# A change to a kernel

A Trainium2 kernel in Tile. Each change is traced through the code before it is run; then its result is given, and at the end why.

## The inputs

From the reference program:

~~~python
kernel_name = 'mk_xattn_ffn_d2_seqx_r4_1a9d7b'
~~~

The reference program's inputs, by name, type and shape:

~~~text
x: float32 [4, 512, 512]
ctx_1024: float32 [4, 512, 256]
L0_xattn_in_proj_w: float32 [512, 256]
L0_xattn_conv_w: float32 [512, 4]
L0_xattn_conv_b: float32 [512]
L0_xattn_x_proj_w: float32 [48, 512]
L0_xattn_dt_proj_w: float32 [512, 16]
L0_xattn_dt_proj_b: float32 [512]
L0_xattn_A_log: float32 [512, 16]
L0_xattn_D: float32 [512]
L0_ffn_gate_weight: float32 [64, 512]
L0_ffn_gate_up_proj: float32 [64, 384, 512]
L0_ffn_down_proj: float32 [64, 512, 192]
L0_ffn_similarity: float32 [64, 64]
L1_xattn_Wq: float32 [512, 2048]
L1_xattn_Wk: float32 [256, 2048]
L1_xattn_Wv: float32 [256, 2048]
L1_xattn_Wo: float32 [2048, 512]
L1_xattn_gq: float32 [128]
L1_xattn_gk: float32 [128]
L1_ffn_w1: float32 [2048, 512]
L1_ffn_w2: float32 [512, 2048]
~~~

## The kernel

This version passes the check below. Parts that the changes do not touch are left out, as marked.

~~~python
from contextlib import ExitStack
import concourse.bass as bass
import concourse.tile as tile
from concourse import mybir
from concourse._compat import with_exitstack
from concourse.masks import make_identity
# ... lines 7 to 12 stand in the diff
AF = mybir.ActivationFunctionType
ALU = mybir.AluOpType
AX = mybir.AxisListType
PSUM = bass.MemoryType.PSUM
DRAM = bass.MemoryType.DRAM
P = 128
B, S, DM = 4, 512, 512
NT = B * S // P
NC = DM // P
# ... lines 22 to 25 left out
E, TOPK, SEL, FI = 64, 8, 4, 192
THRESH = 0.5
FL = FI - P
# ... lines 29 to 36 left out
NOV = (B * S * TOPK - (ROOM[-1] - P + 1)) // P
H, HD = 16, 128
HG = 4
KEYS_LATE = [(b, h) for b in (2, 3) for h in range(8, H)]
DH = 2048
RESET = 1e30
MAGIC = 12582912.0
class Common:
# ... lines 45 to 53 left out
    def gains(self, w):
        nc, pool = self.nc, self.pool
        g = pool.tile([HD, 2], F32, name="gains")
        nc.gpsimd.dma_start(g[:, 0:1], w["gq"])
        nc.gpsimd.dma_start(g[:, 1:2], w["gk"])
        self.gkq = pool.tile([HD, 1], F32, name="gkq")
        nc.gpsimd.tensor_tensor(self.gkq, g[:, 0:1], g[:, 1:2], ALU.mult)
        nc.gpsimd.tensor_scalar(self.gkq, self.gkq, HD ** -0.5, None, ALU.mult)
def rsqrt(nc, pool, out, v, tag):
    shape = list(out.shape)
    r = pool.tile(shape, F32, name=f"rs_r_{tag}", tag=f"rs_r_{tag}")
    t = pool.tile(shape, F32, name=f"rs_t_{tag}", tag=f"rs_t_{tag}")
    nc.scalar.activation(t, v, AF.Sqrt)
    nc.vector.reciprocal(r, t)
    nc.vector.tensor_tensor(t, r, r, ALU.mult)
    nc.vector.tensor_tensor(t, t, v, ALU.mult)
    nc.vector.tensor_scalar(t, t, -0.5, 1.5, ALU.mult, ALU.add)
    nc.vector.tensor_tensor(out, r, t, ALU.mult)
def layernorm_stats(nc, pool, xs, tag):
# ... lines 73 to 75 left out
        st = pool.tile([P, 6], F32, name=f"st_{tag}", tag=f"st_{tag}")
# ... lines 77 to 81 left out
    rsqrt(nc, pool, rstd, ve, tag)
# ... lines 83 to 95 left out
class Stats:
    def __init__(self, cm, x_all, pool, work):
        self.cm, self.x_all, self.work = cm, x_all, work
        self.all = [pool.tile([P, 2, 4], F32, name=f"s_all{i}") for i in range(NT // 2)]
        self.rstd, self.nmr = ([t[:, :, k] for t in self.all] for k in (2, 3))
    def pair(self, i):
# ... lines 102 to 109 left out
        gp.tensor_tensor(rstd, rstd, self.cm.half.to_broadcast([P, 2]), ALU.pow)
        gp.tensor_tensor(nmr, mv[:, :, 0], rstd, ALU.mult)
        gp.tensor_scalar(nmr, nmr, -1.0, None, ALU.mult)
class Gate:
    W = E + SEL
    def __init__(self, cm, x_all, w, dr, const, work, rows, turned, psum, stats):
        self.cm, self.x_all, self.dr, self.stats = cm, x_all, dr, stats
        self.work, self.rows, self.turned, self.psum = work, rows, turned, psum
# ... lines 118 to 123 left out
    def norm(self, t):
        nc = self.nc
        n, i = divmod(t, 2)
        xn = self.s[t] = self.rows.tile([P, DM], F32, name="g_xn")
        nc.scalar.activation(xn, self.x_all[:, t, :], AF.Identity,
                             bias=self.stats.nmr[n][:, i:i + 1],
                             scale=self.stats.rstd[n][:, i:i + 1])
        nc.sync.dma_start(self.dr["xn"][t * P:(t + 1) * P, :], xn)
    def turn(self, t):
        xn = self.s[t]
        pt = self.s[t] = self.turned.tile([P, NC, P], F32, name="g_pt", tag="pt")
        for c in range(NC):
            self.nc.tensor.transpose(pt[:, c, :], xn[:, c * P:(c + 1) * P], self.cm.ident)
    def take(self, t):
        if t % 2 == 0:
            self.s["xT"] = self.work.tile([P, NC, 2, P], F32, name="g_xT")
        self.nc.scalar.copy(self.s["xT"][:, :, t % 2, :], self.s.pop(t))
# ... lines 141 to 146 left out
    def turn_logits(self, t):
        nc = self.nc
        lT = self.work.tile([E, 2, P], F32, name="g_lT")
        nc.scalar.copy(lT, self.s.pop("plT").rearrange("e (a t) -> e a t", a=2))
# ... lines 151 to 153 left out
    def exps(self, t):
        nc, pl = self.nc, self.s.pop("pl")
        nmx = self.work.tile([P, 2], F32, name="g_nmx")
        nc.vector.tensor_reduce(nmx, pl, AX.X, ALU.max, negate=True)
        for a in range(2):
            z = self.s[t - 1 + a] = self.work.tile([P, 3, self.W], F32, name=f"g_z{a}")
            nc.gpsimd.memset(z[:, 0, E:], 2.0)
            nc.gpsimd.memset(z[:, 1, E:], 0.0)
            nc.scalar.activation(z[:, 0, 0:E], pl[:, a, :], AF.Exp, bias=nmx[:, a:a + 1])
# ... lines 163 to 175 left out
def ssm_phase(ctx, cm, x_all, w, kv, router_stats):
    tc, nc = cm.tc, cm.nc
    pool = {n: ctx.enter_context(tc.tile_pool(name=f"a_p{n}", bufs=n)) for n in (1, 2, 3, 4, 5)}
    cp = ctx.enter_context(tc.tile_pool(name="a_const", bufs=1))
    small = ctx.enter_context(tc.tile_pool(name="a_small", bufs=2))
    dp = ctx.enter_context(tc.tile_pool(name="a_dram", bufs=1, space=DRAM))
    ps = ctx.enter_context(tc.tile_pool(name="a_ps", bufs=1, space=PSUM))
    py = ctx.enter_context(tc.tile_pool(name="a_py", bufs=1, space=PSUM))
# ... lines 184 to 191 left out
    st = {}
    def load_ctx(b, again=False):
# ... lines 194 to 198 left out
        st[b] = dict(ctx=t, u=[], gz=[], delta=[], du=[], bb=[], cb=[],
                     mv=small.tile([P, NC, 2], F32, name="mv"))
    winT = cp.tile([P, KC, DM], F32, name="winT")
# ... lines 202 to 213 left out
    for at, rows_ in ((slice(0, DR), slice(0, DR)), (slice(R // 2, R), slice(DR, DR + 2 * DS))):
# ... lines 215 to 264 left out
        nc.scalar.activation(u, pin, AF.Identity, bias=vecs["conv_b"][:, c:c + 1],
                             scale=vecs["conv_w"][:, c, DC - 1:])
# ... lines 267 to 354 left out
    def values(b, n, Wv):
        g, kc = divmod(n, S // P)
        pv = pvs[b, n] = ps.tile([P, HG * HD], F32, name="pv")
        at = slice(kc * P, (kc + 1) * P)
        for k in range(KC):
            nc.tensor.matmul(pv, st[b]["ctx"][:, k, at], Wv[:, k, :], start=k == 0,
                             stop=k == KC - 1)
# ... lines 362 to 375 left out
    def decays(q, early=False):
        if q < len(seq) and q not in dAs:
# ... lines 378 to 380 left out
            for j in range(2):
                n = 2 * i + j
                nc.scalar.activation(dAs[q][:, j, :], st[b]["delta"][c], AF.Exp,
# ... lines 384 to 400 left out
    def sums(q):
# ... lines 402 to 411 left out
    def direct(b, c):
        st[b]["Du"] = pool[1].tile([P, S], F32, name="Du")
        nc.scalar.activation(st[b]["Du"], st[b]["u"][c], AF.Copy, scale=vecs["D"][:, c:c + 1])
# ... lines 415 to 420 left out
    def take_gate(b, c):
        s = st[b]
        s["gzT"] = pool[1].tile([P, NC, P], F32, name="gzT")
        nc.scalar.copy(s["gzT"], s["pgz"])
# ... lines 425 to 429 left out
    def ahead(b, s):
# ... lines 431 to 434 left out
        if s == 20 and b + 1 < B:
            load_ctx(b + 1)
        if s == 20 and b + 1 == B:
# ... lines 438 to 448 left out
    def ahead_ends(b, s):
        if s in (22, 28):
            decays((b - 1) * SL + s + 2, early=True)
        if 0 < s < 21:
            c, j = divmod(s - 1, 5)
# ... lines 454 to 462 left out
    keys = Keys(cm, w, kv, cm.k_small, lambda n: pool[1].tile([P, S], F32, name=f"k_{n}"),
# ... lines 464 to 476 left out
    for b in range(B - 1):
# ... lines 478 to 480 left out
    last_q = (B - 1) * SL
    for h in range(H):
# ... lines 483 to 516 left out
    for q, (b, c, i) in enumerate(seq):
        inputs(q + 2)
        ahead_of = b + 1 < B and q % 2 == 0 and q > 0
# ... lines 520 to 532 left out
        if q % SL == 8 and b + 1 < B:
# ... lines 534 to 543 left out
        if b + 1 < B:
# ... lines 545 to 549 left out
        if q % 2:
            values((b + 1) % B, q % SL // 2, wvs[q // 8])
        elif q > 0 and not ahead_of:
            take_values(*last)
        last = (b + 1) % B, q % SL // 2
        sums(q - 1)
# ... lines 556 to 560 left out
        if b + 1 < B:
# ... lines 562 to 565 left out
    sums(len(seq) - 1)
# ... lines 567 to 571 left out
    result(B - 1, NC - 1)
def bmid(ap, n):
    return ap.unsqueeze(1).to_broadcast([ap.shape[0], n, ap.shape[1]])
@with_exitstack
def moe_phase(ctx, cm, x_all, w, kv, dr, router_stats, out):
    tc, nc = cm.tc, cm.nc
    order = ctx.enter_context(ExitStack())
    order.enter_context(tc.manual_schedule())
    ssm_phase(cm, x_all, w, kv, router_stats)
    keep = ctx.enter_context(tc.tile_pool(name="b_keep", bufs=1))
    dp = ctx.enter_context(tc.tile_pool(name="b_dram", bufs=1, space=DRAM))
    y_dram = dp.tile([ROWS[E], DM], F32, name="y_dram")
# ... lines 584 to 591 stand in the diff
    tern = Ternary(cm, keep, w)
# ... lines 593 to 598 stand in the diff
            route(cm, x_all, w, dr, router_stats, r, more, late, keys, ex)
            ctx_k = ex.run(tern, more, late, keys, kv)
        order.close()
        many = nc.values_load(r["many"][0:1, 0:1], min_val=0, max_val=NOV)
        with tc.If(many > 0):
            rest(cm, x_all, w, dr["xn"], z_dram, r, many)
    with tc.manual_schedule():
        attend(cm, x_all, w, kv, y_dram, r["wk"], r["pos"], tern, late, ctx_k, keys.wk, out)
# ... lines 607 to 612 left out
def combine_slot(cm, pool, x_all, y_dram, wk, pos, t, k):
    nc = cm.nc
    yg = gather(nc, pool, "yg", DM, y_dram[:, :], pos[:, t, k:k + 1])
# ... lines 616 to 618 left out
def route(ctx, cm, x_all, w, dr, router_stats, r, more, late, keys, ex):
    tc, nc = cm.tc, cm.nc
    cp = ctx.enter_context(tc.tile_pool(name="r_const", bufs=1))
# ... lines 622 to 633 left out
    def iota(shape, name, pattern, mult=0, dtype=I32, long=False):
        t = late.tile(shape, dtype, name=name, tag="hq") if long else cp.tile(shape, dtype, name=name)
        gp.iota(t, pattern=pattern, base=0, channel_multiplier=mult)
        return t
    def cast(t, name, dtype=F32):
        f = c[name] = cp.tile(list(t.shape), dtype, name=name)
        act.copy(f, t)
# ... lines 641 to 650 left out
    def made(name, shape, pattern, mult=0, dtype=F32):
        casts.append((iota(shape, f"{name}_i", pattern, mult, long=name == "bias"), name, dtype))
# ... lines 653 to 657 left out
    def lanes():
        c["lanes"] = cp.tile([E, P], F16, name="lanes")
        act.copy(c["lanes"], c["lane"][0:E, :].to_broadcast([E, P]))
    def rows_16():
        c["col"] = iota([P, 3, E, 2], "col", [[1, 3], [16, E], [0, 2]], dtype=I16)
    def lanes_16():
        c["lin"] = iota([P, P, 2], "lin", [[1, P], [0, 2]], dtype=I16)
# ... lines 665 to 668 left out
    left = [(1, h) for h in list(range(H // 2, H)) + list(range(5, H // 2))]
    left += [(b, h) for b in (2, 3) for h in range(5, H // 2)]
    banks = dict(pk="k", kpss="k")
    def load_keys():
        gp.dma_start(k_ctx, w["ctxT"][:, S:2 * S].rearrange("(k p) s -> p k s", p=P))
        keys.load(H // 2, H, late, "hid", gp)
        keys.load(5, H // 2, more, "slot_tmp", gp)
        load_ctx(2, more, "wt")
# ... lines 677 to 681 left out
    def key_row(n):
        if n == "sq":
            return cp.tile([P, S], F32, name="k_sq")
        if not kTs:
            t = late.tile([P, 2, S], F32, name="k_kT", tag="hq")
# ... lines 687 to 697 left out
    m48 = r["m48"] = more.tile([P, NT, 2, E], F16, name="m48")
    mT = late.tile([E, NT, P], F16, name="mT", tag="Th")
# ... lines 700 to 702 left out
    def count(t):
# ... lines 704 to 707 left out
        h, i = divmod(t, HALF)
# ... lines 709 to 711 left out
    def take_mask(h):
        act.copy(mT[:, h * HALF:(h + 1) * HALF, :], c["mT", h])
    def mapping():
        def col(a, name):
# ... lines 716 to 718 left out
            vec.tensor_reduce(s, d, AX.X, ALU.add)
# ... lines 720 to 746 left out
        r["map"] = more.tile([E, E], F32, name="map")
        vec.tensor_copy(r["map"], c["map"])
    chosen = r["chosen"] = more.tile([P, NT, E], F16, name="chosen")
# ... lines 750 to 755 left out
    def add_half():
        with nc.allow_low_precision("whole numbers up to 8"):
            vec.tensor_reduce(half_sum, chosen[:, 0:HALF, :].rearrange("p t e -> p e t"), AX.X, ALU.add)
    def ranks(h):
# ... lines 760 to 762 left out
        pe.matmul(pr.rearrange(f), c["onesb"], c["bias"].rearrange(f), start=True, stop=False,
# ... lines 764 to 772 left out
    codes = r["codes"] = more.tile([P, NT, E], F32, name="codes")
    top = r["top"] = more.tile([P, NT, TOPK], F32, name="slot_codes")
    def code(h):
        at = slice(h * HALF, (h + 1) * HALF)
# ... lines 777 to 780 left out
    col = cp.tile([P, NT, TOPK], I16, name="slot_col")
    lin = cp.tile([P, NT, TOPK], I16, name="slot_lin")
    def decode(h):
        at = slice(h * HALF, (h + 1) * HALF)
        v = p2.tile([P, HALF, TOPK], I32, name="v")
        vec.tensor_scalar(v, top[:, at, :], -1.0, None, ALU.add)
        for out, op, by in ((col, ALU.arith_shift_right, 7), (lin, ALU.bitwise_and, P - 1)):
            t = p2.tile([P, HALF, TOPK], I32, name="v2")
            vec.tensor_scalar(t, v, by, None, op)
            vec.tensor_copy(out[:, at, :], t)
    def onehots(t):
        def equal(name, numbers, made, n):
            pool, tag = (p3, "g_xn") if name == "ol" else (p2, "g_xT")
            o = pool.tile([P, SL // 2, n, 2], F16, name=name, tag=tag)
            k = numbers[:, t, :].rearrange("p (a b) -> p a b", b=2).unsqueeze(2)
            vec.tensor_tensor(o, k.to_broadcast([P, SL // 2, n, 2]),
                              made.unsqueeze(1).to_broadcast([P, SL // 2, n, 2]), ALU.is_equal)
# ... lines 798 to 801 left out
        act.activation(ot, ol, AF.Copy, scale=c["tok"][:, t:t + 1])
# ... lines 803 to 814 left out
    def places():
# ... lines 816 to 821 left out
        ks = cp.tile([E, E], F32, name="keys")
# ... lines 823 to 826 left out
        c["at"] = cp.tile([E, E], F16, name="at")
        vec.tensor_scalar(c["at"], c["e"][0:E, :], place, None, ALU.is_equal)
# ... lines 829 to 833 left out
        vec.tensor_copy(r["widx"], rows)
# ... lines 835 to 845 left out
        vec.tensor_copy(r["tok"], pk)
# ... lines 847 to 943 left out
class Keys:
    KC = CTX // P
    KB = S // P
    def __init__(self, cm, w, kv, small, row, psum, ctx, direct=None):
        self.cm, self.nc, self.w, self.kv = cm, cm.nc, w, kv
        self.small, self.row, self.psum, self.ctx, self.direct = small, row, psum, ctx, direct
# ... lines 950 to 960 left out
        ctx, at = self.ctx(b)
# ... lines 962 to 966 left out
    def evict(self):
# ... lines 968 to 970 left out
        sq, kT = self.row("sq"), self.row("kT")
        self.nc.scalar.activation(sq, pk, AF.Square)
        self.nc.scalar.activation(kT, pk, AF.Copy, scale=self.cm.gkq)
        self.nc.sync.dma_start(self.kv["k"][b, h], kT)
        self.pk, self.sq = None, (b * H + h, sq)
    def squares(self):
        if self.sq is None:
            return
        i, sq = self.sq
# ... lines 980 to 983 left out
        self.sq, self.pss = None, (i, pss)
    def take(self):
# ... lines 986 to 988 left out
        if self.direct is None:
            ms = self.small.tile([P, self.KB], F32, name="k_ms")
        else:
            ms, self.direct = self.direct[:, 0:self.KB], self.direct[:, self.KB:]
        self.nc.scalar.activation(ms, pss, AF.Copy, bias=EPS, scale=1.0 / HD)
# ... lines 994 to 1002 left out
class Expert:
    def __init__(self, cm, wp, sp, yp, ps, pg, po, w, xn_dram):
        self.cm, self.nc = cm, cm.nc
        self.wp, self.sp, self.yp, self.ps, self.pg, self.po = wp, sp, yp, ps, pg, po
# ... lines 1007 to 1055 left out
    def down(self, s, outs):
        nc, n, h, wd, W = self.nc, s["n"], s["h"], s["wd"], DM // 2
        rows = [slice(j * P, j * P + m) for j, m in enumerate(n)]
        halves = slice(0, FL), slice(FL, P)
        narrow = len(n) == 3 and n[2] <= P // 2
        wide = n[:2] if narrow else n
        pos = [self.po.tile([P, DM], F32, name="po") for _ in n]
# ... lines 1063 to 1086 left out
class Experts:
    def __init__(self, cm, w, dr, y_dram, r, wp):
        self.cm, self.w, self.dr, self.y_dram, self.r, self.wp = cm, w, dr, y_dram, r, wp
        self.st = [{} for _ in range(E)]
# ... lines 1091 to 1102 left out
    def run_in(self, ctx, tern, more, late, keys, kv):
        cm, ex, st = self.cm, self.ex, self.st
        tc = cm.tc
        ex.sp = ctx.enter_context(tc.tile_pool(name="e_s", bufs=2))
        ex.yp = ctx.enter_context(tc.tile_pool(name="e_y", bufs=3))
        ex.ps = ctx.enter_context(tc.tile_pool(name="e_ps", bufs=2, space=PSUM))
        ex.pg = ctx.enter_context(tc.tile_pool(name="e_pg", bufs=3, space=PSUM))
        ex.po = ctx.enter_context(tc.tile_pool(name="e_po", bufs=3, space=PSUM))
        tp = ctx.enter_context(tc.tile_pool(name="e_t", bufs=2))
        ctx_k = late_contexts(keys, self.w, late)
        slots, norms = slot_tasks(cm, self.dr, kv, self.r, more, ex.ps)
# ... lines 1114 to 1116 left out
        held = []
# ... lines 1118 to 1147 left out
def slot_tasks(cm, dr, kv, r, pool, ps):
# ... lines 1149 to 1152 left out
    wt = r["weights"] = pool.tile([P, NT, E], F32, name="wt", tag="wt")
# ... lines 1154 to 1196 left out
    def weigh(n):
        if n == 0:
            vec.tensor_tensor(wt, wt, r["m48"][:, :, 0, :], ALU.mult)
        elif n == 1:
# ... lines 1201 to 1203 left out
            vec.reciprocal(s, s)
            vec.tensor_tensor(wt, wt, s.unsqueeze(2).to_broadcast([P, NT, E]), ALU.mult)
    def remap(q):
        at = slice(q * NC, (q + 1) * NC)
# ... lines 1208 to 1211 left out
        act.copy(wT, pt)
        def left():
# ... lines 1214 to 1216 left out
            act.copy(wt[:, at, :], pw)
# ... lines 1218 to 1230 left out
    def weight(k, n):
        if n == 0:
            vec.tensor_tensor(tmp, codes, top[:, :, k:k + 1].to_broadcast([P, NT, E]),
# ... lines 1234 to 1236 left out
        else:
            vec.tensor_reduce(r["wk"][:, :, k:k + 1], tmp, AX.X, ALU.add)
# ... lines 1239 to 1244 left out
    KB = S // P
    late = {b * H + h for b, h in KEYS_LATE}
    cols = []
    for k in range(B * H + 1):
        if k < B * H and k not in late:
            if not cols or cols[-1][1] < k * KB:
                cols.append([k * KB, k * KB])
            cols[-1][1] += KB
    n = sum(c1 - c0 for c0, c1 in cols)
    def key_norms(step):
        if step == 0:
            c["rk"] = pool.tile([P, n], F32, name="krk")
            at = 0
            for c0, c1 in cols:
                nc.sync.dma_start(c["rk"][:, at:at + c1 - c0], kv["ms"][:, c0:c1])
                at += c1 - c0
        elif step == 1:
            rsqrt(nc, pool, c["rk"], c["rk"], "k")
            return lambda: None
        else:
# ... lines 1265 to 1268 left out
            act.copy(rows[0:a1 - a0, :], pt[0:a1 - a0, :])
            at = 0
            for c0, c1 in cols:
                lo, hi = max(at, a0), min(at + c1 - c0, a1)
                if lo < hi:
                    nc.sync.dma_start(kv["r"][c0 + lo - at:c0 + hi - at, :],
# ... lines 1275 to 1283 left out
def rest(ctx, cm, x_all, w, xn_dram, z_dram, r, many):
    tc, nc = cm.tc, cm.nc
    vec, gp = nc.vector, nc.gpsimd
    cp = ctx.enter_context(tc.tile_pool(name="o_const", bufs=1))
    p2 = ctx.enter_context(tc.tile_pool(name="o_p2", bufs=2))
    shape = [P, NT, TOPK]
    def iota(shape, name, pattern, mult=0, dtype=F32):
        t = cp.tile(shape, I32, name=f"o_{name}_i")
# ... lines 1292 to 1299 left out
    tokf = iota([P, NT], "tok", [[P, NT]], mult=1)
    lane = iota([P, 1], "lane", [[0, 1]], mult=1)
    tok = cp.tile([P, NOV], I32, name="o_tok")
    widx = cp.tile([P, NOV], I32, name="o_widx")
    with tc.tile_pool(name="o_ps", bufs=1, space=PSUM) as ps:
# ... lines 1305 to 1327 left out
        v = cp.tile(shape, I32, name="o_v")
        vec.tensor_scalar(v, r["top"], -1.0, None, ALU.add)
        ei, ri = (cp.tile(shape, I32, name=f"o_{n}i") for n in "er")
# ... lines 1331 to 1336 left out
        for k in range(TOPK):
            oh = p2.tile([P, NT, E], F32, name="o_oh")
            vec.tensor_tensor(oh, ef[:, :, k:k + 1].to_broadcast([P, NT, E]), bmid(iota_e, NT),
                              ALU.is_equal)
            for out, what in ((row, bmid(shifts, NT)), (over, bmid(rooms, NT)),
                              (wo, r["weights"])):
                sel = p2.tile([P, NT, E], F32, name="o_sel")
                vec.tensor_tensor(sel, oh, what, ALU.mult)
                vec.tensor_reduce(out[:, :, k:k + 1], sel, AX.X, ALU.add)
# ... lines 1346 to 1355 left out
        pos = cp.tile(shape, I32, name="o_pos")
        vec.tensor_copy(pos, rowz)
        rowi = cp.tile(shape, I32, name="o_rowi")
        vec.tensor_copy(rowi, row)
        parts = []
        for name, op, by in (("blk", ALU.arith_shift_right, 7), ("lin", ALU.bitwise_and, P - 1)):
            ti = cp.tile(shape, I32, name=f"o_{name}_i")
# ... lines 1363 to 1376 left out
        vec.tensor_copy(tok, ptok)
# ... lines 1378 to 1384 left out
        vec.tensor_copy(widx, rows)
    zero = cp.tile([P, DM], F32, name="o_zero")
# ... lines 1387 to 1393 left out
    with tc.For_i(0, many, 1) as i:
        at = wp.tile([P, 2], I32, name="o_at")
        vec.tensor_copy(at[:, 0:1], tok[:, bass.ds(i, 1)])
        vec.tensor_copy(at[:, 1:2], widx[:, bass.ds(i, 1)])
        s = ex.load(at[:, 1:2], [at[:, 0:1]])
        ex.turn_x(s, 0)
        for m in range(3):
            ex.gate_up(s, m)
        ex.down(s, [z_dram[bass.ds(i * P, P), :]])
    combine(cm, x_all, z_dram, wo, pos)
# ... lines 1404 to 1410 stand in the diff
        self.ws = [keep.tile([P, 1], F32, name=f"ws{n}") for n in (1, 2)]
    def tasks(self, pool, ps):
        cm, nc = self.cm, self.cm.nc
        L = NC * DH // (2 * NC)
        def load(n, c):
            t = pool.tile([P, L], F32, name="wf")
            if n == 0:
                nc.sync.dma_start(t, self.w["w1T"][c // 2 * P:(c // 2 + 1) * P,
                                                   c % 2 * L:(c % 2 + 1) * L])
            else:
                k = L // DM
# ... lines 1422 to 1430 left out
        def add(n, c):
            nc.vector.tensor_reduce(self.part[n][:, c:c + 1], ready.pop(0), AX.X, ALU.add,
                                    apply_absolute_value=True)
            fetch()
        def mean(n):
            one = pool.tile([P, 1], F32, name="wone")
            nc.vector.tensor_reduce(one, self.part[n], AX.X, ALU.add)
            def left():
                pm = ps.tile([P, 1], F32, name="pm", tag="pt")
                nc.tensor.matmul(pm, cm.ones, one, start=True, stop=True)
                nc.vector.tensor_scalar(self.mean[n], pm, 1.0 / (DM * DH), EPS, ALU.mult, ALU.max)
                nc.vector.reciprocal(self.ws[n], self.mean[n])
            return left
        def round_(n, c):
# ... lines 1445 to 1451 stand in the diff
        for n in range(2):
            calls += [(add, n, c) for c in range(2 * NC)] + [(mean, n)]
            calls += [(round_, n, c) for c in range(2 * NC)]
        return [lambda f=f, a=a: f(*a) for f, *a in calls]
def quantize(nc, out, t, scale):
    nc.vector.tensor_scalar(t, t, scale, MAGIC, ALU.mult, ALU.add)
    nc.gpsimd.tensor_scalar(out, t, -MAGIC, 1.0, ALU.add, ALU.mult)
@with_exitstack
def attend(ctx, cm, x_all, w, kv, y_dram, wk, pos, tern, late, ctx_k, wk_k, out):
    tc, nc = cm.tc, cm.nc
    pool = {n: ctx.enter_context(tc.tile_pool(name=f"c_p{n}", bufs=n)) for n in (1, 2, 3, 4, 7)}
    small = ctx.enter_context(tc.tile_pool(name="c_small", bufs=3))
    pmm = ctx.enter_context(tc.tile_pool(name="c_pmm", bufs=3, space=PSUM))
    psc = ctx.enter_context(tc.tile_pool(name="c_psc", bufs=2, space=PSUM))
    ptr = ctx.enter_context(tc.tile_pool(name="c_ptr", bufs=2, space=PSUM))
    pav = ctx.enter_context(tc.tile_pool(name="c_pav", bufs=1, space=PSUM))
    W4 = HG * HD
    KB = S // P
    NG4 = H // HG
    half = pool[1].tile([P, HG], F32, name="half")
    nc.vector.memset(half, -0.5)
    groups = [(b, g) for b in range(B) for g in range(NG4)]
    heads = [(b, g, h) for b, g in groups for h in range(HG)]
    xnTs, st = {}, {}
    ks, vs, eTs, oTs, es = {}, {}, {}, {}, {}
    rows = [(t, k) for t in range(NT) for k in range(TOPK)]
    ygs = []
    def fetch(n, into=None):
        for _ in range(n):
            t, k = rows.pop(0)
            yg = pool[4].tile([P, DM], F32, name="yg") if into is None else into
# ... lines 1483 to 1491 left out
    def stats(t, name):
        sts = small.tile([P, 6], F32, name=f"st_{name}")
        nc.vector.bn_stats(sts, x_all[:, t, :])
        mv = small.tile([P, 2], F32, name=f"mv_{name}")
        nc.vector.bn_aggr(mv, sts)
        ve = small.tile([P, 1], F32, name=f"ve_{name}")
        nc.gpsimd.tensor_scalar(ve, mv[:, 1:2], EPS, None, ALU.add)
        rstd = small.tile([P, 1], F32, name=f"rstd_{name}")
        nc.gpsimd.tensor_tensor(rstd, ve, half[:, 0:1], ALU.pow)
        st[name, t] = mv, rstd
    def normed(t, name):
        mv, rstd = st.pop((name, t))
        xn = st[name, t] = pool[1].tile([P, DM], F32, name=f"xn_{name}")
        nc.vector.tensor_scalar(xn, x_all[:, t, :], mv[:, 0:1], rstd, ALU.subtract, ALU.mult)
        return xn
    def turn_x(t):
# ... lines 1508 to 1512 left out
        nc.scalar.copy(xnTs[t], pt)
# ... lines 1514 to 1520 left out
    def load_o(b, g):
        s = st[b, g]
        s["Wo"] = pool[2].tile([P, HG, DM], F32, name="Wo")
        nc.sync.dma_start(s["Wo"], w["Wo"][g * W4:(g + 1) * W4, :].rearrange("(h p) e -> p h e",
                                                                             p=P))
    def load_kv(n):
        if n < len(heads):
            b, g, h = heads[n]
            kT = pool[3].tile([HD, S], F32, name="kT")
            nc.sync.dma_start(kT, kv["k"][b, g * HG + h])
            rk = pool[2].tile([HD, S], F32, name="rk")
            first = (b * H + g * HG + h) * KB
            r = kv["r"][first:first + KB, :].rearrange("n p -> (n p)")
            nc.sync.dma_start(rk, r.unsqueeze(0).to_broadcast([HD, S]))
            vs[n] = pool[4].tile([P, KB, HD], F32, name="v")
            nc.sync.dma_start(vs[n], kv["v"][b, g, :, :, h * HD:(h + 1) * HD])
            ks[n] = kT, rk
    def norm_k(n, by=nc.gpsimd):
        if n < len(heads):
            kT, rk = ks[n]
            by.tensor_tensor(kT, kT, rk, ALU.mult)
            ks[n] = kT
    def queries(b, g, i):
        s = st[b, g]
        pq = pmm.tile([P, HG, HD], F32, name="pq", tag="pmm")
# ... lines 1546 to 1548 left out
        sq = pool[1].tile([P, HG, HD], F32, name="sq")
        nc.scalar.activation(sq, pq, AF.Square)
        s["q"] = pq, sq
    def norm_q(b, g):
        pq, sq = st[b, g]["q"]
        ms = small.tile([P, HG], F32, name="qms")
        nc.vector.tensor_reduce(ms, sq, AX.X, ALU.add)
        rq = small.tile([P, HG], F32, name="rq")
        nc.gpsimd.tensor_scalar(ms, ms, 1.0 / HD, EPS, ALU.mult, ALU.add)
        nc.gpsimd.tensor_tensor(rq, ms, half, ALU.pow)
        st[b, g]["q"] = pq, rq
    def scale_q(b, g):
        pq, rq = st[b, g]["q"]
        qn = st[b, g]["q"] = pool[1].tile([P, HG, HD], F32, name="qn")
        nc.vector.tensor_tensor(qn, pq, rq.unsqueeze(2).to_broadcast([P, HG, HD]), ALU.mult)
    def turn_q(b, g, i):
        s = st[b, g]
        if i == 0:
            s["qT"] = pool[2].tile([HD, HG, S], F32, name="qT")
# ... lines 1568 to 1570 left out
            nc.tensor.transpose(pt[:, h, :], qn[:, h, :], cm.ident)
        nc.scalar.copy(s["qT"][:, :, i * P:(i + 1) * P], pt)
    def scores(n, i):
        b, g, h = heads[n]
        pscore = psc.tile([P, S], F32, name="psc")
        nc.tensor.matmul(pscore, st[b, g]["qT"][:, h, i * P:(i + 1) * P], ks[n],
# ... lines 1577 to 1593 stand in the diff
            nc.tensor.transpose(pt[:, kc, :], e[:, kc * P:(kc + 1) * P], cm.ident)
        nc.scalar.copy(eTs[n][:, :, i * P:(i + 1) * P], pt)
    def values(n):
        po = pav.tile([HD, S], F32, name="po")
        eT, v = eTs.pop(n), vs.pop(n)
# ... lines 1599 to 1605 stand in the diff
        for h in range(HG):
            nc.tensor.matmul(px, oTs[j * HG + h][:, i * P:(i + 1) * P], st[b, g]["Wo"][:, h, :],
                             start=h == 0, stop=h == HG - 1)
        st["px", i] = px
    def take_projected(j, i):
        xv = x_all[:, groups[j][0] * NC + i, :]
        nc.vector.tensor_tensor(xv, xv, st.pop(("px", i)), ALU.add)
    NH = DH // P
# ... lines 1614 to 1616 left out
    ff = {}
    def scales(mx, wm, name):
        nc.vector.tensor_scalar(mx, mx, EPS, None, ALU.max)
        sc = small.tile([P, 1], F32, name=f"sc{name}")
        nc.vector.reciprocal(sc, mx)
        nc.vector.tensor_scalar(sc, sc, 127.0, None, ALU.mult)
        de = small.tile([P, 1], F32, name=f"de{name}")
        nc.vector.tensor_scalar(de, mx, 1.0 / 127.0, wm, ALU.mult, ALU.mult)
        return sc, de
    def turn_b(qT, q, n, name, by_dma):
        if by_dma:
            nc.sync.dma_start_transpose(qT, q)
# ... lines 1629 to 1632 left out
        nc.scalar.copy(qT, pt)
    def ffn_x(t):
        xn = normed(t, "d")
        mx = small.tile([P, 1], F32, name="mxa")
        nc.vector.tensor_reduce(mx, xn, AX.X, ALU.max, apply_absolute_value=True)
        ff[t] = scales(mx, tern.mean[0], "a")
    def ffn_xq(t):
        sc, de = ff.pop(t)
        xq = pool[1].tile([P, DM], BF16, name="xq")
        quantize(nc, xq, st.pop(("d", t)), sc)
        ff[t] = de, xq
    def ffn_xT(t):
        de, xq = ff.pop(t)
        xT = pool[1].tile([P, NC, P], BF16, name="Tx")
        turn_b(xT, xq, NC, "x", t < NT - NC)
        ff[t] = de, xT
    def ffn_up(t, half):
# ... lines 1650 to 1656 stand in the diff
        de, xT = ff["up", t]
        hid = ff[t][0]
        for n in range(2 * half, 2 * half + 2):
            ph = pmm.tile([P, CH], F32, name="ph", tag="pmm")
            for c in range(NC):
                nc.tensor.matmul(ph, xT[:, c, :], w1[:, c, n * CH:(n + 1) * CH],
                                 start=c == 0, stop=c == NC - 1)
            nc.scalar.activation(hid[:, n * CH:(n + 1) * CH], ph, AF.Gelu, scale=de)
    def ffn_max(t, n):
        hid, hmx = ff[t]
        nc.vector.tensor_reduce(hmx[:, n:n + 1], hid[:, n * CH:(n + 1) * CH], AX.X, ALU.max,
                                apply_absolute_value=True)
    def ffn_h(t):
        hid, hmx = ff.pop(t)
        mx = small.tile([P, 1], F32, name="mxb")
        nc.vector.tensor_reduce(mx, hmx, AX.X, ALU.max)
        turn = t >= NT - NC and t % 2
        hq = (pool[2] if turn else late).tile([P, DH], BF16, name="hq", tag="qT" if turn else "hq")
        ff[t] = hid, hq, *scales(mx, tern.mean[1], "b")
    def ffn_hq(t, n):
        hid, hq, sc, de = ff[t]
        at = slice(n * CH, (n + 1) * CH)
        quantize(nc, hq[:, at], hid[:, at], sc)
    def ffn_hT(t, n):
        hid, hq, sc, de = ff[t]
        if n == 0:
            ff["hT"] = late.tile([P, NH, P], BF16, name="Th")
        turn_b(ff["hT"][:, n * 8:(n + 1) * 8, :], hq[:, n * 8 * P:(n + 1) * 8 * P], 8, "h",
               t < NT - NC)
    def ffn_down(t, half):
        if half == 0:
            ff["po", t] = pmm.tile([P, DM], F32, name="pf", tag="pmm")
        po, hT = ff["po", t], ff["hT"]
        for c in range(half * NH // 2, (half + 1) * NH // 2):
            nc.tensor.matmul(po, hT[:, c, :], w2[:, c, :], start=c == 0, stop=c == NH - 1)
# ... lines 1692 to 1698 stand in the diff
    front, back = {}, {}
    def put(where, u, f, *a):
        where.setdefault(u, []).append((f, *a))
    last = len(groups) - 1
    for n, (b, g, h) in enumerate(heads):
        j = n // HG
        u = n * KB
        if j < last and j > 0:
            after = groups[j + 1]
            put(front, u + 1, queries, *after, h)
            put(back, u + 2, norm_q, *after)
            put(back, u + 3, scale_q, *after)
            put(front, u + 4, turn_q, *after, h)
        if j > 0:
            put(front, u + 4, project, j - 1, h)
            put(back, u + 5, take_projected, j - 1, h)
        if h == 0:
            put(back, u, load_q, j + 2)
            put(back, u + 1, load_o, b, g)
        put(back, u + 3, load_kv, n + 3)
        put(back, u + 3, norm_k, n + 2)
        at = n % H
        if b + 1 < B:
            for k in range(3):
                if 0 <= 3 * (at - 2) + k < NC * TOPK:
                    put(back, u + k, add, 1)
            if 0 <= 3 * (at - 1) < NC * TOPK:
                put(back, u + 2, fetch, min(3, NC * TOPK - 3 * (at - 1)))
            if at >= 11 and at < 15:
                t = (b + 1) * NC + at - 11
                put(back, u + 1, stats, t, "c")
                put(back, u + 3, normed, t, "c")
                put(front, u + 4, turn_x, t)
        if b > 0 and h == 1:
            t = (b - 1) * NC + g
            put(back, u + 2, stats, t, "d")
            put(back, u + 4, ffn_x, t)
            put(back, u + 5, ffn_xq, t)
            put(front, u + 6, ffn_xT, t)
            put(front, u + 7, ffn_up, t, 0)
            put(front, u + 11, ffn_up, t, 1)
            for k, at in enumerate((8, 9, 12, 12)):
                put(back, u + at, ffn_max, t, k)
            put(back, u + 12, ffn_h, t)
            for k in range(4):
                put(back, u + 13 + k // 2, ffn_hq, t, k)
            put(front, u + 14, ffn_hT, t, 0)
            put(front, u + 15, ffn_hT, t, 1)
# ... lines 1747 to 1753 stand in the diff
    n_ms = len(KEYS_LATE) * KB
    ms = pool[1].tile([P, n_ms], F32, name="k_ms")
    def key_row(n):
        return pool[7].tile([P, S], F32, name=f"k_{n}", tag="oT")
    def key_bank(shape, name):
        if name == "kpss":
            return pav.tile(shape, F32, name=name, tag="po")
        return psc.tile(shape, F32, name=name, tag="psc")
    keys = Keys(cm, w, kv, small, key_row, key_bank,
                lambda b: (ctx_k[b], 0), direct=ms)
    keys.wk = wk_k
    first = KEYS_LATE[0][1]
    steps = []
    def later(time, f, *a):
# ... lines 1768 to 1774 stand in the diff
        at = n % 16 - KB
        if n >= 16 and 0 <= at < KB:
            at = -1
        later(START + n * GAP, fetch, 1, places[at] if at >= 0 else None)
        later(START + n * GAP + FLIGHT, add, 1)
    left = list(KEYS_LATE)
# ... lines 1781 to 1791 left out
    for i in range(H // 2):
        later(2.6 * i, some_keys)
    later(FRONT + 0.4, key_ends)
    for i in range(NC):
# ... lines 1796 to 1798 left out
        at = FRONT + i * WINDOW
# ... lines 1800 to 1809 left out
        later(at + 12.1, scores, 0, i)
# ... lines 1811 to 1813 left out
        if i < KB - 1:
            later(at + 14.7, weights, 0, i)
        if i < KB - 2:
            later(at + 15, turn, 0, i)
    for f, n, time in ((load_q, 0, 9.5), (load_kv, 0, 14.5), (load_q, 1, 17.5), (load_kv, 1, 44),
                       (load_kv, 2, 50)):
        later(time, f, n)
# ... lines 1821 to 1827 stand in the diff
        rows = pool[1].tile([n_ms, P], F32, name="k_rows", tag="xn_d")
        nc.scalar.copy(rows, pr)
        for b in (2, 3):
            at = (b * H + first) * KB
            nc.sync.dma_start(kv["r"][at:at + n_ms // 2, :],
                              rows[(b - 2) * n_ms // 2:(b - 1) * n_ms // 2, :])
    for *_, f, a in sorted(steps, key=lambda x: x[:2]):
        f(*a)
    assert not left
    load_q(2)
    load_o(0, 0)
    load_kv(3)
    put(back, KB * 3 + 4, last_norms)
# ... lines 1841 to 1857 stand in the diff
        do(back, u)
    assert not front
    t0 = (B - 1) * NC
    def first(i):
        take_projected(last, i)
        stats(t0 + i, "d")
    for i in range(2):
        project(last, i, psc, "psc")
# ... lines 1866 to 1870 left out
    for i in range(NC + 1):
# ... lines 1872 to 1878 left out
        if i + 2 < NC:
            project(last, i + 2, psc, "psc")
# ... lines 1881 to 1893 left out
        if i > 0:
            ffn_y(t - 1)
            store(t - 1)
# ... lines 1897 to 1899 left out
def whole(ctx, tc, io):
    nc = tc.nc
    keep = ctx.enter_context(tc.tile_pool(name="keep", bufs=1))
    x_all = keep.tile([P, NT, DM], F32, name="x_all")
    cm = Common(tc, keep)
    dp = ctx.enter_context(tc.tile_pool(name="kv", bufs=1, space=DRAM))
# ... lines 1906 to 1912 stand in the diff
    stats = Stats(cm, x_all, keep, cm.k_small)
    moe_phase(cm, x_all, io, kv, dr, stats, io["out"])
def kernel(**inputs):
    import numpy as np
    import concourse.bacc as bacc
    from concourse.bass_utils import run_bass_kernel_spmd
# ... lines 1919 to 1925 left out
    arrays = {
        "x": get("x").reshape(B * S, DM),
        "ctxT": get("ctx_1024").reshape(B * S, CTX).T,
# ... lines 1929 to 1934 left out
        "dt_proj_b": get(a + "dt_proj_b").reshape(1, DM),
# ... lines 1936 to 1941 left out
        .reshape(E * P, 2 * DM),
# ... lines 1943 to 1947 left out
        "gq": get(c + "gq").reshape(HD, 1),
        "gk": get(c + "gk").reshape(HD, 1),
# ... lines 1950 to 1956 left out
    io["out"] = nc.dram_tensor("out", (B * S, DM), F32, kind="ExternalOutput").ap()
# ... lines 1958 to 1960 left out
    return r.results[0]["out"].reshape(B, S, DM)
~~~

## The check

Each version is built for the chip and then run in the instruction-level simulator with its race detector on. The run must end, and the outputs must be finite and agree with the reference within bounds. A version can fail by a data race, a semaphore race, a deadlock, NaN or inf, wrong values, a read of memory that it has not written, or a refusal by the build. The simulator fills memory that was never written with NaN and refuses most reads of bytes that still belong to an earlier tile. Tile gives a tile its slot at its first write; tiles of one tag take their slots in the order in which the code first writes them, while other ready work may be reordered; a deadlock over slots is found when the kernel is built.

## Change 1, to the kernel above

~~~diff
--- before.py
+++ after.py
@@ -7,6 +7,7 @@
 F32 = mybir.dt.float32
 F16 = mybir.dt.float16
 BF16 = mybir.dt.bfloat16
+F8 = mybir.dt.float8e4
 I16 = mybir.dt.int16
 I32 = mybir.dt.int32
 U32 = mybir.dt.uint32
@@ -584,8 +585,6 @@
     z_dram = dp.tile([NOV * P, DM], F32, name="z_dram")
     r = dict(wk=keep.tile([P, NT, TOPK], F32, name="wk"),
              pos=keep.tile([P, NT, TOPK], I32, name="pos"),
-             tok=keep.tile([P, 3, E], I32, name="tok"),
-             widx=keep.tile([P, E], I32, name="widx"),
              nov=keep.tile([E, 1], F32, name="nov"),
              room=keep.tile([E, 1], F32, name="room"),
              many=keep.tile([1, 1], I32, name="many"))
@@ -593,6 +592,8 @@
     late = ctx.enter_context(tc.tile_pool(name="b_late", bufs=1))
     with ExitStack() as es:
         more = es.enter_context(tc.tile_pool(name="b_more", bufs=1))
+        r["tok"] = more.tile([P, 3, E], I32, name="tok")
+        r["widx"] = more.tile([P, E], I32, name="widx")
         keys = Keys(cm, w, kv, cm.k_small, None, None, None)
         with tc.tile_pool(name="e_w", bufs=4) as wp:
             ex = Experts(cm, w, dr, y_dram, r, wp)
@@ -1404,7 +1405,7 @@
 class Ternary:
     def __init__(self, cm, keep, w):
         self.cm, self.w = cm, w
-        self.out = [keep.tile([P, NC * DH], BF16, name=f"w{n}") for n in (1, 2)]
+        self.out = [keep.tile([P, NC * DH], F8, name=f"w{n}") for n in (1, 2)]
         self.mean = [keep.tile([P, 1], F32, name=f"wmean{n}") for n in (1, 2)]
         self.identb = keep.tile([P, P], BF16, name="identb")
         self.part = [keep.tile([P, 2 * NC], F32, name=f"part{n}") for n in (1, 2)]
@@ -1445,7 +1446,8 @@
             t = ready.pop(0)
             nc.vector.tensor_scalar(t, t, self.ws[n], 1.0, ALU.mult, ALU.min)
             nc.vector.tensor_scalar(t, t, -1.0, MAGIC, ALU.max, ALU.add)
-            nc.scalar.activation(self.out[n][:, c * L:(c + 1) * L], t, AF.Copy, bias=-MAGIC)
+            nc.scalar.activation(self.out[n][:, c * L:(c + 1) * L], t, AF.Copy, bias=-MAGIC,
+                                 saturate=False)
             fetch()
         nc.vector.tensor_copy(self.identb, cm.ident)
         calls = [(fetch,), (fetch,)]
@@ -1577,17 +1579,54 @@
                          start=True, stop=True)
         mx = small.tile([P, 1], F32, name="mx")
         nc.vector.tensor_reduce(mx, pscore, AX.X, ALU.max, negate=True)
-        e = pool[3].tile([P, S], F32, name="e")
+        e = pool[2].tile([P, S], F32, name="e")
         tot = small.tile([P, 1], F32, name="tot")
         nc.scalar.activation(e, pscore, AF.Exp, bias=mx, accum_out=tot)
         es[n, i] = e, tot
+    def by_pe(n):
+        return n == 0 or n == len(heads) - 1
+    sums, planes, turned, rows_r = {}, {}, {}, {}
+    def exps(n, i):
+        b, g, h = heads[n]
+        if i == 0:
+            sums[n] = small.tile([P, KB], F32, name="sums")
+        pscore = psc.tile([P, S], F32, name="psc")
+        nc.tensor.matmul(pscore, st[b, g]["qT"][:, h, i * P:(i + 1) * P], ks[n],
+                         start=True, stop=True)
+        mx = small.tile([P, 1], F32, name="mx")
+        nc.vector.tensor_reduce(mx, pscore, AX.X, ALU.max, negate=True)
+        e = pool[2].tile([P, S], F32, name="e")
+        nc.scalar.activation(e, pscore, AF.Exp, bias=mx, accum_out=sums[n][:, i:i + 1])
+        halves = e[:, :].bitcast(I16).rearrange("p (s two) -> p two s", two=2)
+        t = planes[n, i] = pool[2].tile([P, 2, S], I16, name="planes")
+        nc.scalar.copy(t[:, 1], halves[:, 1])
+        nc.gpsimd.tensor_copy(t[:, 0], halves[:, 0])
+    def turn_planes(n, i):
+        t = planes.pop((n, i))
+        out = turned[n, i] = pool[3].tile([P, 2 * KB, P], I16, name="turned")
+        nc.sync.dma_start_transpose(out, t.rearrange("p two s -> p (two s)"))
+    def join(n, i):
+        if i == 0:
+            eTs[n] = pool[2].tile([P, KB, S], F32, name="eT")
+        t = turned.pop((n, i))
+        out = eTs[n][:, :, :].bitcast(I16).rearrange("p k (s two) -> p two k s", two=2)
+        at = slice(i * P, (i + 1) * P)
+        nc.vector.tensor_copy(out[:, 1, :, at], t[:, KB:])
+        nc.scalar.copy(out[:, 0, :, at], t[:, 0:KB])
+    def store_sums(n):
+        t = sums.pop(n)
+        nc.vector.reciprocal(t, t)
+        nc.sync.dma_start(kv["sums"][n].rearrange("(i p) -> p i", p=P), t)
+    def load_sums(n):
+        r = rows_r[n] = pool[1].tile([HD, S], F32, name="r_sums")
+        nc.sync.dma_start(r, kv["sums"][n].unsqueeze(0).to_broadcast([HD, S]))
     def weights(n, i):
         e, tot = es[n, i]
         nc.vector.reciprocal(tot, tot)
         nc.vector.tensor_scalar(e, e, tot, None, ALU.mult)
     def turn(n, i):
         if i == 0:
-            eTs[n] = pool[1].tile([P, KB, S], F32, name="eT")
+            eTs[n] = pool[2].tile([P, KB, S], F32, name="eT")
         e, _ = es.pop((n, i))
         pt = ptr.tile([P, KB, P], F32, name="pet", tag="pt")
         for kc in range(KB):
@@ -1599,7 +1638,10 @@
         for kc in range(KB):
             nc.tensor.matmul(po, v[:, kc, :], eT[:, kc, :], start=kc == 0, stop=kc == KB - 1)
         oTs[n] = pool[7].tile([HD, S], F32, name="oT")
-        nc.scalar.copy(oTs[n], po)
+        if n in rows_r:
+            nc.vector.tensor_tensor(oTs[n], po, rows_r.pop(n), ALU.mult)
+        else:
+            nc.scalar.copy(oTs[n], po)
     def project(j, i, pool=pmm, tag="pmm"):
         b, g = groups[j]
         px = pool.tile([P, DM], F32, name="px", tag=tag)
@@ -1650,7 +1692,7 @@
         if half == 0:
             de, xT = ff.pop(t)
             turn = t >= NT - NC and t % 2
-            hid = (pool[1] if turn else late).tile([P, DH], F32, name="hid",
+            hid = (pool[2] if turn else late).tile([P, DH], F32, name="hid",
                                                    tag="eT" if turn else "hid")
             ff[t] = hid, small.tile([P, DH // CH], F32, name="hmx")
             ff["up", t] = de, xT
@@ -1692,7 +1734,7 @@
     def ffn_y(t):
         *_, de = ff.pop(t)
         po = ff.pop(("po", t))
-        y = ff[t] = pool[1].tile([P, DM], F32, name="y", tag="sq" if t >= NT - NC else "xn_d")
+        y = ff[t] = pool[1].tile([P, DM], F32, name="y", tag="sq" if t >= NT - NC else "r_sums")
         nc.vector.scalar_tensor_tensor(y, po, de, x_all[:, t, :], ALU.mult, ALU.add)
     def store(t):
         nc.sync.dma_start(out[t * P:(t + 1) * P, :], ff.pop(t))
@@ -1747,7 +1789,7 @@
             put(front, u + 15, ffn_down, t, 0)
             put(front, u + 19, ffn_down, t, 1)
             put(back, u + 20, ffn_y, t)
-            put(back, u + 21, store, t)
+            put(back, u + 20, store, t)
     def do(where, u):
         for f, *a in where.pop(u, []):
             f(*a)
@@ -1768,7 +1810,7 @@
         steps.append((time, len(steps), f, a))
     START, GAP, FLIGHT = 3.0, 1.35, 6.0
     FRONT, WINDOW = 21.0, 14.5
-    wide = [pool[1].tile([P, KB, S], F32, name="yg_first", tag="eT")]
+    wide = [pool[2].tile([P, KB, S], F32, name="yg_first", tag="eT")]
     wide += [pool[2].tile([P, HG, DM], F32, name="yg_more", tag="Wo") for _ in range(2)]
     places = [t[:, k] for t in wide for k in range(KB)]
     for n in range(NC * TOPK):
@@ -1821,7 +1863,7 @@
     for n in range(3):
         later(FRONT + (0, 2.5, 3.2)[n] * WINDOW + 9, norm_k, n, nc.vector)
     def last_norms():
-        rsqrt(nc, small, ms, ms, "late")
+        rsqrt(nc, pool[1], ms, ms, "late")
     def last_keys():
         pr = ptr.tile([n_ms, P], F32, name="pkr", tag="pt")
         nc.tensor.transpose(pr, ms, cm.ident)
@@ -1841,17 +1883,30 @@
     put(back, KB * 5 + 4, last_keys)
     for u in range(KB, len(heads) * KB + 2):
         n, i = divmod(u, KB)
+        m, k = divmod(u - 2, KB)
+        if by_pe(m):
+            turn(m, k)
         if n < len(heads):
-            scores(n, i)
-        if i == 2:
+            (scores if by_pe(n) else exps)(n, i)
+            if not by_pe(n):
+                turn_planes(n, i)
+        if i == 2 and by_pe(n - 1):
             values(n - 1)
-        turn(*divmod(u - 2, KB))
+        if i == 3 and not by_pe(n - 1):
+            values(n - 1)
+        if not by_pe(m):
+            join(m, k)
         do(front, u)
-        if n < len(heads):
-            weights(*divmod(u - 1, KB))
+        if i == 2 and not by_pe(n - 1):
+            load_sums(n - 1)
+        m, k = divmod(u - 1, KB)
+        if n < len(heads) and by_pe(m):
+            weights(m, k)
         do(back, u)
+        if i == 0 and not by_pe(n - 1):
+            store_sums(n - 1)
         if u == len(heads) * KB:
-            weights(*divmod(u - 1, KB))
+            weights(m, k)
     values(len(heads) - 1)
     for u in range(u + 1, u + 10):
         do(front, u)
@@ -1906,7 +1961,8 @@
     kv = dict(v=dp.tile([B, H // HG, P, S // P, HG * HD], F32, name="v_dram"),
               k=dp.tile([B, H, HD, S], F32, name="k_dram"),
               ms=dp.tile([P, B * H * (S // P)], F32, name="ms_dram"),
-              r=dp.tile([B * H * (S // P), P], F32, name="r_dram"))
+              r=dp.tile([B * H * (S // P), P], F32, name="r_dram"),
+              sums=dp.tile([B * H, S], F32, name="sums_dram"))
     dr = dict(xn=dp.tile([B * S, DM], F32, name="xn_dram"),
               z=dp.tile([NT, P, 3, Gate.W], F32, name="z_dram"))
     cm.k_small = ctx.enter_context(tc.tile_pool(name="k_small", bufs=2))
~~~

### Trace

1. Hunks in order.
- `F8 = mybir.dt.float8e4`: a new dtype name.
- `tok` and `widx` move from pool `keep` to `more`.
- `Ternary.out`: two `[P, 8192]` tiles go from BF16 to F8; the rounding activation gains `saturate=False`.
- `e` goes from `pool[3]` to `pool[2]`, `eT` from `pool[1]` to `pool[2]`. New: `exps`, `turn_planes`, `join`, `store_sums`, `load_sums`, with tags `planes`, `turned`, `sums`, `r_sums`.
- `values`: optional DVE multiply out of PSUM `po`.
- `hid` and `yg_first` follow `eT` into `pool[2]`; `y` takes tag `r_sums`; `store` moves from `u + 21` to `u + 20`; the late `rsqrt` temporaries move to `pool[1]`.
- The main loop is rewritten; a DRAM tile `sums` is added.

2. `tok` and `widx`. Is either touched after `more` closes? `route`, `ex.run` and `rest` all stand inside `with ExitStack() as es`. `attend` receives only `r["wk"]` and `r["pos"]`. Both keys are set before `Experts(cm, w, dr, y_dram, r, wp)`. This closes.

3. F8 weights. `t` is clamped to [-1, 1], has MAGIC added (rounding to a whole number), and the activation subtracts MAGIC: -1, 0 or 1, exact in float8e4. Saturation therefore never matters to the value. The matmul has bf16 `xT` or `hT` stationary and fp8 `w1[:, c, ...]` moving. The Trainium skill states that fp8 without DoubleRow runs at bf16 speed, one element per cell, but does not say that bf16 and fp8 may not be mixed. The views `w1` and `w2` are in lines left out. Some build risk remains in the mixed dtypes and the keyword.

4. Values of the new path. `e` viewed as I16 is `[P, 1024]`; `halves` is `[P, 2, 512]` with stride 2 elements. Plane 0 is the low half, plane 1 the high. ScalarE and GpSimd copy int16 to int16; 16-bit integers survive fp32 exactly, so no bits change. The transpose source is `[P, 1024]`, the output `[P, 8, P]`: blocks 0..3 from the low plane, 4..7 from the high. `join` writes `t[:, KB:]` to `two = 1` and `t[:, 0:KB]` to `two = 0`, shapes `[P, 4, 128]` both sides. Key kc*128+p of query i*128+q reaches `eT[p, kc, i*128+q]`, what `turn` produces. Four joins cover all 512 columns of both halves, so no byte of `eT` is unwritten at `values`.

5. Is the transpose legal? It is issued from `nc.sync`, writes SBUF, has 2-byte elements and 128 partitions. The Trainium skill's DMA page names bf16 and fp16 for the 2-byte rule; I16 has the same width and the engine moves bytes. Its page also warns that transposes from two streams corrupt each other; here all visible ones, `turn_b` included, issue from `nc.sync`. One stream, so that closes; the dtype remains a small build risk.

6. Softmax scale. `exps` writes `sums[n][:, i:i+1]` by `accum_out`; `store_sums` takes reciprocals and writes row n as i*128+p. `load_sums` broadcasts that row over HD partitions, so column s carries the reciprocal for query s. `po` is `[HD, S]`, and `oT = po * r` normalises each query. One operand is PSUM, one SBUF: legal on VectorE. The DRAM write has a 4-byte strided run, slow; the skill gives no prohibition.

7. Loop, first trips. Before it, `e(0,0)` and `e(0,1)` have been turned and `e(0,2)`, `e(0,3)` are live, filling both `e` slots. u=4: m,k=(0,2), `turn(0,2)` precedes `exps(1,0)`, so the slot is free in program order; then `weights(0,3)`. u=5: `turn(0,3)` precedes `exps(1,1)`. u=6: `values(0)`, then `join(1,0)`. u=7: `by_pe(0)` skips the new `values`. u=8: `store_sums(1)`. u=10: `load_sums(1)`. u=11: `values(1)`. The last `join(1,3)` was at u=9, before it. Row 1 is written before it is read.

8. Loop, end. n=62: exps at 248..251, joins at 250..253, store at 252, load at 254, values at 255. n=63: scores at 252..255, `turn` at 254..257, weights at 253, 254, 255 and finally 256 through the last `if`, with (m,k)=(63,3). `turn(63,2)` at 256 and `turn(63,3)` at 257 follow their weights. `values(63)` follows the loop. `turn(63,0)` at 254 precedes `scores(63,2)`, so two `e` slots suffice.

9. Slots of `eT`, under `manual_schedule`. Does `join(n,0)` at 4n+2 wait on a reader issued later? `eT(n-1)` is read at 4n+3, but with two slots the claim falls on `eT(n-2)`, read at 4n-1. For n=63, `turn(63,0)` at 254 claims the slot of `eT(61)`, read at 251. `yg_first` is used for places 0..3 only by fetches 4..7 (the second round sets `at = -1`), whose last add is at 3+7*1.35+6=18.45, while `eT(0)` begins at 36. No cycle.

10. Slots of the other tags. `turned` is written at u and joined at u+2: at u live ones are u-2, u-1, u, three slots. `planes` is consumed by the transpose of the same u. `sums` has two live of three. `oT` in `pool[7]`: `oT(4j+2)` at 16j+15 makes seven live from 4j-4; `oT(4j+3)` comes at 16j+19, after `project(j-1, 3)` at 16j+16. `v`: `load_kv(m)` at back 4(m-3)+3 claims v(m-4), whose `values` runs earlier.

11. `r_sums` with one slot, shared with `y`. `ffn_y` and `store` both fall at u+20, i=0. `load_sums` is at i=2 and its reader at i=3. With the store left at u+21 it would still precede i=2; either way the intervals are disjoint. The last shared `y`, from n=61, is at 264, after the last `r_sums` reader at 255.

12. Cross-engine cycle? DVE at trip u waits in `join` for the transpose of u-2, which waits on ACT and GpSimd copies of u-2, issued earlier. The multiply in `values` waits for the load of the previous trip, which waits for the store two trips before that load. Every wait points backwards.

13. Space in `attend`, per partition: `eT` +8192, `e` -2048, `planes` +4096, `turned` +6144, `r_sums` +2048, sum +18432. Against it: F8 -16384, `tok` and `widx` -1024, two late `rsqrt` tiles of 256 B losing two copies each -1024. Result 0, plus 96 for three small padded `sums`. The full total cannot be formed from the printed lines, but growth is near nil. Earlier phases only shrink.

14. Weighing. No order or slot fault appears. The riskiest new access is the read of DRAM `sums` by `load_sums`; `store_sums` at i=0 of the same trip group, on a tracked DRAM tile, closes it. The residual risk is a build refusal over the mixed fp8 matmul, the I16 transpose, the strided store or the last bytes of SBUF. The forecast is a pass.

Verdict before the run: it passes the check (chance of passing: 77 in 100).

### Result

The version passed the check. It also gave the right result on a Trainium2 chip.

## Why change 1 passed

A near version deadlocked:

~~~text
DeadlockException: Deadlock detected!
Tile xn_d_15496 (needed by I-15497, InstTensorScalarPtr from kernel.py::1507) is waiting for a slot of tag 'xn_d' (without tag= or offset=, a tile's tag is its name) of pool 'c_p1' (bufs=1); all of that tag's slots are held by y_15494.
Tile psc_15571 (needed by I-15572, InstMatmult from kernel.py::1594) is waiting for a slot of tag 'psc' (without tag= or offset=, a tile's tag is its name) of pool 'c_psc' (bufs=2); all of that tag's slots are held by psc_15509, psc_15537.
If the tiles on a line above must be live at the same time, raise bufs= for their tag or give some of them another tag.
  line 2011, in kernel: with tile.TileContext(nc) as tc:
~~~

From that version to this one:

~~~diff
--- before.py
+++ after.py
@@ -1735,5 +1735,5 @@
         *_, de = ff.pop(t)
         po = ff.pop(("po", t))
-        y = ff[t] = pool[1].tile([P, DM], F32, name="y", tag="sq" if t >= NT - NC else "xn_d")
+        y = ff[t] = pool[1].tile([P, DM], F32, name="y", tag="sq" if t >= NT - NC else "r_sums")
         nc.vector.scalar_tensor_tensor(y, po, de, x_all[:, t, :], ALU.mult, ALU.add)
     def store(t):
@@ -1790,5 +1790,5 @@
             put(front, u + 19, ffn_down, t, 1)
             put(back, u + 20, ffn_y, t)
-            put(back, u + 21, store, t)
+            put(back, u + 20, store, t)
     def do(where, u):
         for f, *a in where.pop(u, []):
@@ -1884,16 +1884,19 @@
     for u in range(KB, len(heads) * KB + 2):
         n, i = divmod(u, KB)
+        m, k = divmod(u - 2, KB)
+        if by_pe(m):
+            turn(m, k)
         if n < len(heads):
             (scores if by_pe(n) else exps)(n, i)
             if not by_pe(n):
                 turn_planes(n, i)
-        m, k = divmod(u - 2, KB)
         if i == 2 and by_pe(n - 1):
             values(n - 1)
         if i == 3 and not by_pe(n - 1):
             values(n - 1)
-        (turn if by_pe(m) else join)(m, k)
+        if not by_pe(m):
+            join(m, k)
         do(front, u)
-        if i == 1 and not by_pe(n - 1):
+        if i == 2 and not by_pe(n - 1):
             load_sums(n - 1)
         m, k = divmod(u - 1, KB)
~~~

The weakest place is the slot of `y`. `ffn_y(t)` runs at `back` u+20, where the next group's `ffn_x`, put at (u+16)+4, runs after it and calls `normed(t, "d")`.

In the near version `y` held the only `xn_d` slot and its store waited until u+21. The message shows this: `xn_d_15496`, needed by a TensorScalarPtr, waits on `y_15494`. That VectorE write blocks the later `mx` reductions. The `psc` line, a matmul with both slots held, fits scores left unread behind it. The closing link is likely: at u+20 `store_sums` puts its transfer on `nc.sync` ahead of `store`, and its reciprocal stands behind the blocked write; at u+21 `turn_planes` precedes `store` there too, and its transpose needs planes made from `e`, whose bias is the blocked `mx`. Tile's slot rule, stated in the message, together with the written order that `manual_schedule` keeps on each engine, decides the case.

Here `y` takes `r_sums`, so `normed` no longer waits on it, and `store` at u+20 is put before that `ffn_x`. The load at i == 2 follows `y` and its store at i == 0; `values` reads `r_sums` at i == 3, before the next `y`.

The kernel before the change had the same `xn_d` sharing and u+21 store, but no `store_sums` or `turn_planes` on `nc.sync` ahead of it. Each edit alone: not run.

The trace in hindsight. The forecast was right. Step 11 decided most: it places `y`, its store, the load and the reader in the one `r_sums` slot. Step 12's "Every wait points backwards" holds for this version, but no step examines why `y` left `xn_d` or the `normed` call at u+20, so the near cycle went untraced.

One slip in step 13: "Earlier phases only shrink" is wrong for `ssm_phase`, which ends before `b_keep` opens; its change is 0.

The pass settles the doubts of steps 3, 5, 6 and 13: the fp8 operand beside bf16, `saturate=False`, the I16 transpose, the 4-byte strided store and the space. Step 3 rested on left-out `w1` and `w2`; step 13 could not form the full total.

To carry over. When a change puts a transfer that depends on VectorE ahead of a store on the same DMA-issuing queue, recheck every single-slot tag that the store frees, and whether a VectorE write waiting for that slot is issued before the store.
